# A change to a kernel

A Trainium2 kernel in raw Bass. Each change is traced through the code before it is run; then its result is given, and at the end why.

## The inputs

The reference program's inputs, by name, type and shape:

~~~text
L0_attn_x: float32 [16, 512, 128]
L0_attn_gate_w: float32 [8, 128]
L0_attn_q_w: float32 [128, 128]
L0_attn_k_w: float32 [8, 128, 128]
L0_attn_v_w: float32 [8, 128, 128]
L0_attn_fmq1_w: float32 [16, 16]
L0_attn_fmq2_w: float32 [16, 16]
L0_attn_fmk1_w: float32 [16, 16]
L0_attn_fmk2_w: float32 [16, 16]
L0_attn_norm_w: float32 [16]
L0_attn_o_w: float32 [128, 128]
L0_ffn_lin0_w: float32 [128, 128]
L0_ffn_lin0_b: float32 [128]
L0_ffn_swi1_w1: float32 [128, 128]
L0_ffn_swi1_b1: float32 [128]
L0_ffn_swi1_w2: float32 [128, 128]
L0_ffn_swi1_b2: float32 [128]
L0_ffn_gate_w: float32 [8, 128]
L0_ffn_exp_w1: float32 [8, 128, 128]
L0_ffn_exp_w3: float32 [8, 128, 128]
L0_ffn_exp_w2: float32 [8, 128, 128]
L0_ffn_sh_w1: float32 [128, 256]
L0_ffn_sh_w3: float32 [128, 256]
L0_ffn_sh_w2: float32 [256, 128]
L0_ffn_lin1_w: float32 [128, 128]
L0_ffn_lin1_b: float32 [128]
L0_ffn_swi2_w1: float32 [128, 128]
L0_ffn_swi2_b1: float32 [128]
L0_ffn_swi2_w2: float32 [128, 128]
L0_ffn_swi2_b2: float32 [128]
L0_c: float32 [16, 128]
L0_wmod: float32 [128, 768]
~~~

## The kernel

This version passes the check below. Parts that the changes do not touch are left out, as marked.

~~~python
from contextlib import ExitStack
import concourse.bass as bass
from concourse import mybir
ALU = mybir.AluOpType
ACT = mybir.ActivationFunctionType
AX = mybir.AxisListType
F32 = mybir.dt.float32
F32R = mybir.dt.float32r
BF16 = mybir.dt.bfloat16
U32 = mybir.dt.uint32
I32 = mybir.dt.int32
P = 128
D = 128
NB = 16
S = 512
NT = S // P
TILES = NB * NT
E = 8
TOPA = 2
TOPF = 4
CAP = 256
H = 8
DK = 16
ROW = 2 * D
KV = 3 * P
SUPER = (4, 6, 6)
BLOCKS = tuple(-(-(NT * TOPA * n + E - 1) // 4) * 4 for n in SUPER)
NS = len(SUPER)
B0 = tuple(sum(SUPER[:s]) for s in range(NS + 1))
C0 = tuple(sum(BLOCKS[:s]) for s in range(NS + 1))
NBK = C0[NS]
PAIRS = NBK // 2
SH = 2
EPS = 1e-5
BIG = 1.0e4
LOW = -1.0e30
ZW = 1024
def bcast(ap, shape):
    return ap.to_broadcast(shape) if hasattr(ap, "to_broadcast") else ap.broadcast_to(shape)
def past(eng, semaphore, value):
    if not isinstance(value, int) or value > 0:
        eng.wait_ge(semaphore, value)
def adaln_block(nc, x, gate_wT, q_w, k_w, v_wT, fmT, norm_c, o_wT, lin0, lin0_b, s1w1, s1b1, s1w2, s1b2, fgateT,
                ew1, ew3, ew2, shw1, shw3, shw2, lin1, lin1_b, s2w1, s2b1, s2w2, s2b2, cT, wmod, out):
    ctx = ExitStack()
    with ctx:
        def sb(name, shape, dt=F32):
            return ctx.enter_context(nc.sbuf_tensor(name, shape, dt))
        def sem(name):
            return ctx.enter_context(nc.semaphore(name))
        hs = [nc.dram_tensor(f"routed_rows{s}", [BLOCKS[s] * P, ROW], F32, kind="Internal").ap() for s in range(NS)]
        orow = [nc.dram_tensor(f"attended_rows{s}", [BLOCKS[s] * P, D], F32, kind="Internal").ap() for s in range(NS)]
        gr = nc.dram_tensor("gate_rows", [NB, D], F32, kind="Internal").ap()
        cw = nc.dram_tensor("weight_rows", [NB, E * NT, P], F32, kind="Internal").ap()
        bank = [ctx.enter_context(nc.psum_tensor(f"bank{i}", [P, 512], F32)) for i in range(4)]
        wide = ctx.enter_context(nc.psum_tensor("wide", [P, 4, 512], F32))
        bank += [wide[:, i, :] for i in range(4)]
        PASSES = ((0, 0), (1, 0), (0, 1))
        x_all = sb("x_all", [P, TILES, D])
        hq = sb("hq", [P, TILES, ROW])
        ident = sb("ident", [P, P])
        headm = sb("headm", [P, P])
        parity = sb("parity", [P, 2])
# ... lines 64 to 81 left out
        def pb(name, shape, dt=F32):
            return pa.enter_context(nc.sbuf_tensor(name, shape, dt))
# ... lines 84 to 88 left out
        def kept(name, shape, dt=F32):
            return pp.enter_context(nc.sbuf_tensor(name, shape, dt))
        gst = kept("gst", [P, 2, NT * TOPA, D])
        NV = NT * H + NT
# ... lines 93 to 100 left out
        RT = 4 * NT
# ... lines 102 to 111 left out
        CHUNKS = (2, 4, 4)
        ROWS = tuple(n // c for n, c in zip(BLOCKS, CHUNKS))
# ... lines 114 to 119 left out
        before = wq[:, :, :, :].rearrange("p b e i -> p (b e i)")[:, 0:E * E].rearrange("p (e f) -> p e f", e=E)
        sel127 = logit[:, :, :].rearrange("p t e -> p (t e)")
        slot, first, ends = (wfull[:, :, :].rearrange("q b t -> q (b t)")[:, NBK * i:NBK * i + NBK] for i in range(3))
        which = kept("which", [P, NBK])
# ... lines 124 to 128 left out
        def early(name, shape, dt=F32):
            return ph.enter_context(nc.sbuf_tensor(name, shape, dt))
# ... lines 131 to 149 left out
        def chosen(s0, s1):
            if s0 < 2:
                return selb[:, NT * B0[s0]:NT * B0[s1], :]
            return selb_late[:, NT * (B0[s0] - B0[2]):NT * (B0[s1] - B0[2]), :]
        MASKS = 17 + 2 * NS
        IDENT, HEADM, NW1 = 2, 5, 6 + 6 + 10
        QUARTER = NB // 4
        XB = (0, 1, QUARTER, 2 * QUARTER, 3 * QUARTER, NB)
        NORM = {2: (QUARTER, 2 * QUARTER), 6: (2 * QUARTER, 3 * QUARTER), 10: (3 * QUARTER, NB)}
        COUNT = 5
        CHOOSE, COUNTS, BASES, SEGMENTS = 1, (8,), 11, 15
        TABLE = {1: 17, 2: 34}
        FOLD = (2, 3, 4, 7, 8, 9, 10, 11)
        HIGH, LOWS = 6, 8
        EXPONENT, WEIGHTS = 50, 52
        LINEAR = 60
# ... lines 166 to 183 left out
        s_xT = sem("normalised_turned")
# ... lines 185 to 214 left out
        def scatter(pool, t, k):
            s = sum(t >= NT * b for b in B0[1:])
            pool.indirect_dma_start(hs[s], bass.IndirectOffsetOnAxis(idxs[:, t, k:k + 1], 0), hq[:, t, :], None,
                                    bounds_check=BLOCKS[s] * P - 1, oob_is_err=False).then_inc(s_scat[s], 16)
        def newton(dve, link, var, y, t):
            link(dve.tensor_scalar(y.bitcast(I32), var.bitcast(I32), -0.5, float(0x5f3759df), ALU.mult, ALU.add))
            for _ in range(3):
                link(dve.tensor_tensor(t, y, y, ALU.mult))
                link(dve.scalar_tensor_tensor(out=t, in0=t, scalar=-0.5, in1=var, op0=ALU.mult, op1=ALU.mult))
                link(dve.scalar_tensor_tensor(out=y, in0=t, scalar=1.5, in1=y, op0=ALU.add, op1=ALU.mult))
        def norm_stats(dve, link, mean, stats, var, t):
            link(dve.tensor_tensor(mean, stats[:, :, 1], stats[:, :, 4], ALU.add))
            link(dve.tensor_scalar(mean, mean, 0.5, None, ALU.mult))
            link(dve.tensor_tensor(t, stats[:, :, 1], stats[:, :, 4], ALU.subtract))
            link(dve.tensor_tensor(t, t, t, ALU.mult))
            link(dve.tensor_scalar(t, t, 0.25, EPS, ALU.mult, ALU.add))
            link(dve.tensor_tensor(var, stats[:, :, 2], stats[:, :, 5], ALU.add))
            link(dve.scalar_tensor_tensor(out=var, in0=var, scalar=1.0 / D, in1=t, op0=ALU.mult, op1=ALU.add))
        def tiles_of(lo, hi):
            return slice(NT * lo, NT * hi)
        def views(s0, s1):
            tiles = tiles_of(B0[s0], B0[s1])
            return [v[:, tiles, :] for v in (tw[0], tw[1], tw[3], tw[2], selp, lg)] + [v[:, tiles] for v in ta]
        count = [0]
        def chained(dve, ins):
            count[0] += 1
            ins.then_inc(s_ch, 1)
            dve.wait_ge(s_ch, count[0])
        def choose(dve, s0, s1, part):
# ... lines 244 to 268 left out
        def keep_counts(dve, s, ps):
            one, two, upto, t, prod, pos, m, kept, row = views(s, s + 1)
            size = NT * SUPER[s]
            chained(dve, dve.tensor_copy(pos, ps[:, 0:size * E].rearrange("p (t e) -> p t e", e=E)))
            chained(dve, dve.tensor_copy(upto, ps[:, size * E:2 * size * E].rearrange("p (t e) -> p t e", e=E)))
# ... lines 274 to 288 left out
        def indices(dve, s, k):
            one, two, upto, t, prod, pos, m, kept, row = views(s, s + 1)
            chained(dve, dve.tensor_tensor(prod, (one, two)[k], pos, ALU.mult))
            chained(dve, dve.tensor_reduce(row, prod, AX.X, ALU.add))
            chained(dve, dve.tensor_copy(idxs[:, tiles_of(B0[s], B0[s + 1]), k], row))
            if k:
                dve.sem_inc(s_routed, 1)
# ... lines 296 to 401 left out
        def count_group(pe, s, ps):
            pe.wait_ge(s_selb, min(s, 2) + 1)
            nt = NT * SUPER[s]
            flat = chosen(s, s + 1).rearrange("p t e -> p (t e)")
            for d in range(nt):
                pe.matmul(ps[:, d * E:nt * E], (ones if d else tri)[:, :], flat[:, 0:(nt - d) * E],
                          start=(d == 0), stop=(d == nt - 1), skip_group_check=True)
            for d in range(nt):
                mm = pe.matmul(ps[:, (nt + d) * E:2 * nt * E], ones[:, :], flat[:, 0:(nt - d) * E],
                               start=(d == 0), stop=(d == nt - 1), skip_group_check=True)
            mm.then_inc(s_cnt, 1)
        def routing_sync(sp):
# ... lines 414 to 425 left out
            def zero_rows(s):
                zr = BLOCKS[s] * ROW // ZW
                sp.dma_start(hs[s].rearrange("(p r) w -> p (r w)", p=P)
                             .rearrange("p (r w) -> p r w", w=ZW),
                             zero[:, :, :].to_broadcast([P, zr, ZW])).then_inc(s_z[s], 16)
            sp.wait_ge(s_zero, 1)
            zero_rows(0)
# ... lines 433 to 453 left out
        def routing_gpsimd(pool):
            made = [0]
            def link(ins):
                made[0] += 1
                ins.then_inc(s_mask, 1)
                pool.wait_ge(s_mask, made[0])
            pool.memset(zero[:, :, :], 0.0).then_inc(s_zero, 1)
# ... lines 461 to 465 left out
            link(pool.affine_select(out=hv, in_=hv, compare_op=ALU.is_ge, fill=0.0, base=0,
                                    pattern=[[-DK, H], [0, DK]], channel_multiplier=1))
            link(pool.affine_select(out=hv, in_=hv, compare_op=ALU.is_ge, fill=0.0, base=DK - 1,
                                    pattern=[[DK, H], [0, DK]], channel_multiplier=-1))
            link(pool.memset(sel127[:, :], 0.0))
            link(pool.affine_select(out=sel127[:, :], in_=sel127[:, :], compare_op=ALU.not_equal, fill=1.0,
# ... lines 472 to 497 left out
            pool.wait_ge(s_hqq, SUPER[0])
            pool.wait_ge(s_routed, 1)
            for t in range(NT * SUPER[0]):
                turn, third = divmod(t, 3)
                if third == 0:
                    pool.wait_ge(s_qb, 6 + turn)
                elif third == 1:
                    pool.wait_ge(s_hb, 7 + turn)
                else:
                    pool.wait_ge(s_qp, 8 + turn)
                for k in range(TOPA):
                    scatter(pool, t, k)
            pool.wait_ge(s_mod, 1)
            for s in range(1, NS):
                pool.wait_ge(s_z[s], 16)
            pool.memset(vx[:, :, :, :], 0.0).then_inc(s_vx, 1)
        def routing_scalar(act):
            act.wait_ge(s_cl, 32)
            act.activation(cT_s[:, :], cT_s[:, :], ACT.Silu).then_inc(s_silu, 1)
            act.wait_ge(s_fold, 1)
            act.activation(q1T[:, :], bank[6][:, 0:P], ACT.Copy).then_inc(s_wcopy, 1)
            act.activation(q2T[:, :], bank[6][:, P:2 * P], ACT.Copy).then_inc(s_wcopy, 1)
            act.wait_ge(s_mods, 1)
            def step(i, u, at):
                if at < NB:
                    act.wait_ge(s_xT, i + 1)
                    act.activation(hT[:, u, :], bank[0][:, :], ACT.Identity, bias=mods[:, 0, bass.ds(i, 1)],
                                   scale=mods[:, 1, bass.ds(i, 1)]).then_inc(s_hT, 1)
                if at:
                    act.wait_ge(s_hb, i)
                    act.activation(hq[:, bass.ds((i - 1) * NT, NT), 0:D],
                                   bank[6][:, :].rearrange("p (i d) -> p i d", d=D), ACT.Copy).then_inc(s_hqh, 1)
                if at < NB:
                    act.wait_ge(s_qp, i + 1)
                    past(act, s_qf, i - 1)
                    act.activation(q1s[:, u, :], bank[2 + 2 * u][:, :], ACT.Copy).then_inc(s_q1, 1)
                if i in FOLD:
                    e = FOLD.index(i)
                    act.wait_ge(s_fold, 2 + e)
                    act.activation(kvv[:, e, 0:P], bank[1][:, 2 * P:3 * P], ACT.Copy)
                    act.activation(kvv[:, e, 2 * P:3 * P], bank[1][:, 3 * P:4 * P], ACT.Copy).then_inc(s_wcopy, 1)
                if at:
                    act.wait_ge(s_qb, i)
                    act.activation(hq[:, bass.ds((i - 1) * NT, NT), D:ROW],
                                   bank[7][:, :].rearrange("p (i d) -> p i d", d=D), ACT.Copy).then_inc(s_hqq, 1)
            for i in range(NB + 1):
                if i == NB - 4:
                    act.wait_ge(s_wl, 3)
                step(i, i % 2, i)
                if HIGH <= i < HIGH + 3:
                    if i == HIGH:
                        act.wait_ge(s_wts, 16 * NW1)
                    w, parts = ((w1s, w1p), (w3s, w3p), (w2s, w2p))[i - HIGH]
                    act.activation(parts[:, 0, :, :], w[:, :, :], ACT.Copy).then_inc(s_wh, 1)
        def routing_tensor(pe):
            pe.wait_ge(s_silu, 1)
# ... lines 554 to 564 left out
            def step(i, u, at):
                if at < NB:
                    pe.wait_ge(s_xh, i + 1)
                    past(pe, s_hT, i)
                    for k in range(NT):
                        mm = pe.transpose(bank[0][:, k * P:(k + 1) * P], xh[:, u, k, :], ident[:, :])
                    mm.then_inc(s_xT, 1)
                if at:
                    past(pe, s_lg, i - 1)
# ... lines 574 to 622 left out
        def routing_vector(dve):
            def link(ins):
                chained(dve, ins)
            def stats_of(b):
                if b in XB:
                    dve.wait_ge(s_x[XB.index(b)], 16)
                for t in range(NT * b, NT * b + NT):
                    dve.bn_stats(stats[:, t, :], x_all[:, t, :]).then_inc(s_ch, 1)
                count[0] += NT
            def norm_of(lo, hi):
                tiles = tiles_of(lo, hi)
                dve.wait_ge(s_ch, count[0])
                norm_stats(dve, link, mean[:, tiles], stats[:, tiles, :], ta[0][:, tiles], ta[2][:, tiles])
                newton(dve, link, ta[0][:, tiles], rstd[:, tiles], ta[2][:, tiles])
            def bound_gates():
                for j in (2, 5):
                    link(dve.tensor_scalar(sgn[:, :], mods[:, j, :], 0.0, 2.0, ALU.is_ge, ALU.mult))
                    link(dve.tensor_scalar(sgn[:, :], sgn[:, :], -1.0, None, ALU.add))
                    link(dve.tensor_tensor(mods[:, j, :], mods[:, j, :], sgn[:, :], ALU.mult))
                    link(dve.tensor_scalar(mods[:, j, :], mods[:, j, :], 0.25, None, ALU.max))
                    link(dve.tensor_tensor(mods[:, j, :], mods[:, j, :], sgn[:, :], ALU.mult))
            def mask_features(lo, hi):
                for f in range(lo, hi):
                    ins = dve.tensor_tensor(fm[:, f, :], fm[:, f, :], headm[:, :], ALU.mult)
                ins.then_inc(s_bd, 1)
            stats_of(0)
            norm_of(0, 1)
# ... lines 650 to 657 left out
            def normalise(b, u):
                past(dve, s_xT, b - 1)
                for k in range(NT):
                    t = b * NT + k
                    ins = dve.tensor_scalar(xh[:, u, k, :], x_all[:, t, :], mean[:, bass.ds(t, 1)],
                                            rstd[:, bass.ds(t, 1)], ALU.subtract, ALU.mult)
                ins.then_inc(s_xh, 1)
            def step(i, u, at):
                if at < NB - 1:
                    normalise(i + 1, 1 - u)
                if at:
                    dve.wait_ge(s_lgp, i)
                    dve.tensor_copy(lg[:, bass.ds((i - 1) * NT, NT), :],
                                    bank[1][:, 0:NT * E].rearrange("p (i e) -> p i e", e=E)).then_inc(s_lg, 1)
                if at < NB:
                    dve.wait_ge(s_q1, i + 1)
                    past(dve, s_qb, i - 1)
                    dve.scalar_tensor_tensor(out=qT[:, u, :], in0=bank[3 + 2 * u][:, :], scalar=DK ** -0.5,
                                             in1=q1s[:, u, :], op0=ALU.mult, op1=ALU.mult).then_inc(s_qf, 1)
# ... lines 677 to 766 left out
        PERIOD, GATHER, CHAIN, ROUTE = 10, 18, 10, 33
        J1 = [C0[1] + 38 + PERIOD * b for b in range(NB)]
        assert all(J1[B0[s]] - GATHER >= C0[s + 1] + 3 for s in range(NS))
        SPREAD = 21
        FIRST_LATE = sum(j - 18 < NBK for j in J1)
        def at(step, slot, batches=NB):
            b, rest = divmod(slot - step - J1[0], PERIOD)
            return b if rest == 0 and 0 <= b < batches else None
        def group(step, slot):
            b = at(step + 16, slot)
            return b // 4 if b is not None and b % 4 == 3 else None
        def gate_row(b):
            return jm[:, b % 2 * P:(b % 2 + 1) * P]
        def gated(b):
            return jm[:, (2 + b % 2) * P:(3 + b % 2) * P]
        def load_gate(sp, b):
            if b >= 2:
                sp.wait_ge(s_ow, b - 1)
            else:
                sp.wait_ge(s_ws, 1)
            sp.dma_start(gate_row(b), gr[b].unsqueeze(0).to_broadcast([P, D])).then_inc(s_gl[b % 2], 16)
        def halves_of(b):
            return gst[:, b % 2, :, :].rearrange("p (i s) d -> p i s d", s=TOPA)
        def post_pool(pool, slot):
            for k in range(NT * TOPA):
                b = at(max(k // 2, k - 2) - GATHER, slot)
                if b is not None:
# ... lines 794 to 802 left out
                    pool.indirect_dma_start(gst[:, u, k, :], None, orow[s],
                                            bass.IndirectOffsetOnAxis(idxs[:, t, k % TOPA:k % TOPA + 1], 0),
                                            bounds_check=BLOCKS[s] * P - 1, oob_is_err=False).then_inc(s_g[u], 16)
            b = at(-2, slot)
            if b is not None:
# ... lines 808 to 810 left out
                pool.tensor_tensor(gv[:, :, 1, :].rearrange("p i (h d) -> p i h d", d=DK),
                                   gv[:, :, 0, :].rearrange("p i (h d) -> p i h d", d=DK),
                                   r.unsqueeze(3).to_broadcast([P, NT, H, DK]), ALU.mult).then_inc(s_on, 1)
            b = at(-1, slot)
            if b is not None:
# ... lines 816 to 819 left out
        def post_copies(act, slot):
            b = at(0, slot)
            if b is not None:
                act.wait_ge(s_onT, b + 1)
                act.activation(jt[:, :], bank[3][:, :], ACT.Copy).then_inc(s_onc, 1)
            b = at(9, slot)
            if b is not None:
# ... lines 827 to 836 left out
            if r is not None:
# ... lines 838 to 840 left out
                act.activation(wrow[:, :, :], bank[3][0:E * NT, :].rearrange("q (b t) -> q b t", t=P),
                               ACT.Copy).then_inc(s_wc, 1)
        def post_act(act, slot):
            for half in range(2):
                b = at(half - 10, slot)
                if b is not None:
                    act.wait_ge(s_g[b % 2], 16 * NT * TOPA * (b // 2 + 1))
                    act.wait_ge(s_ws, 1)
                    for k in range(4 * half, 4 * half + 4):
                        ins = act.activation(gst[:, b % 2, k, :], gst[:, b % 2, k, :], ACT.Copy,
                                             scale=wslot[:, b * NT + k // TOPA, k % TOPA:k % TOPA + 1])
                    ins.then_inc(s_gw, 1)
            b = at(-7, slot)
            if b is not None:
# ... lines 855 to 857 left out
            if b is not None:
# ... lines 859 to 861 left out
                for i in range(NT):
                    ins = act.activation(js[:, i * D:(i + 1) * D], x_all[:, b * NT + i, :], ACT.Identity,
                                         bias=offset[:, i:i + 1], scale=inv[:, NT * H + i:NT * H + i + 1])
                ins.then_inc(s_fx, 1)
            r = group(2, slot)
            if r is not None:
# ... lines 868 to 870 left out
            def turn_job(src):
                for i in range(NT):
                    mm = pe.transpose(bank[3][:, i * P:(i + 1) * P], src[:, i, :], ident[:, :])
                return mm
            def by_tile(src):
                return src[:, :].rearrange("p (i d) -> p i d", d=D)
            def product(w, src):
                return pe.matmul(bank[3][:, :], w, src, start=True, stop=True)
# ... lines 879 to 947 left out
        def post_dve(dve, slot):
            def invert(b, lo, hi):
                r = slice(0 if b < NB else NT * H, NV if b else NT * H)
                y, v, t = inv[:, r], var[:, r], tmp[:, r]
                if lo == 1 and 0 < b < NB:
                    dve.wait_ge(s_on, b)
                def link(n, ins):
                    ins.then_inc(s_nc, 1)
                    dve.wait_ge(s_nc, CHAIN * b + n)
                for n in range(lo, hi):
# ... lines 958 to 968 left out
            def route(r, part):
                logits = logit[:, :, :]
                m = top[:, :]
                mb = m.unsqueeze(2).to_broadcast([P, RT, E])
                def link(n, ins):
                    ins.then_inc(s_rk, 1)
                    dve.wait_ge(s_rk, ROUTE * r + n)
                if part == 1:
# ... lines 977 to 1015 left out
            if b is not None:
                v = var[:, 0:NT * H]
                dve.wait_ge(s_gq, b + 1)
                dve.tensor_reduce(v.rearrange("p (i h) -> p i h", h=H),
                                  halves_of(b)[:, :, 1, :].rearrange("p i (h d) -> p i h d", d=DK), AX.X,
                                  ALU.add).then_inc(s_cc, 1)
                dve.wait_ge(s_cc, 2 * b + 1)
                dve.tensor_scalar(v, v, 1.0 / DK, EPS, ALU.mult, ALU.add).then_inc(s_cc, 1)
                dve.wait_ge(s_cc, 2 * b + 2)
            b = at(3, slot)
            if b is not None:
                dve.wait_ge(s_x2, b + 1)
                for i in range(NT):
                    ins = dve.bn_stats(bst[:, i, :], x_all[:, b * NT + i, :])
                ins.then_inc(s_ne, 1)
                dve.wait_ge(s_ne, 2 * b + 1)
                for i in range(NT):
                    ins = dve.bn_aggr(mv[:, i, :], bst[:, i, :])
                ins.then_inc(s_ne, 1)
                dve.wait_ge(s_ne, 2 * b + 2)
                dve.tensor_scalar(var[:, NT * H:NV], mv[:, :, 1], EPS, None, ALU.add).then_inc(s_nv, 1)
# ... lines 1037 to 1049 left out
        def store_weights(sp, r):
            sp.wait_ge(s_wc, r + 1)
            sp.dma_start(cw[4 * r:4 * r + 4].rearrange("b q t -> q b t"), wrow[:, :, :]).then_inc(s_cw, 16)
        s_cb = [sem("weight_rows_loaded0"), sem("weight_rows_loaded1")]
        def rows_of(u, lo, hi):
            return hq[:, (u * E + lo) * NT:(u * E + hi) * NT, 0:D]
        def load_weights(sp, b):
            if b % 4 == 0:
                sp.wait_ge(s_cw, 16 * (b // 4 + 1))
            sp.dma_start(rows_of(1 - b % 2, 0, E),
                         cw[b].unsqueeze(0).to_broadcast([P, E * NT, P])).then_inc(s_cb[b % 2], 16)
        ph = ExitStack()
        def tb(name, shape, dt=F32):
            return ph.enter_context(nc.sbuf_tensor(name, shape, dt))
        rows = tb("rows", [P, 3, 2, ROW])
        k1s = tb("k1s", [P, 2, P])
        vx = tb("vx", [P, 6, H, 2 * DK])
        turned = tb("turned", [P, 3, 2, 2, P])
        qx = tb("qx", [P, 2, 2, 2, P])
        att = tb("att", [P, 2, 4, 2 * P])
        sh = tb("sh", [P, 2, P])
        kf, km, qm, sm = (hq[:, 4 * i:4 * i + 4, 0:D] for i in range(4))
        assert NT * B0[1] >= 16
        oTs = tb("oTs", [P, 2 * P])
        ob = tb("ob", [P, 2, 2, D])
        s_ld = [sem(f"rows_loaded{i}") for i in range(3)]
        s_t = sem("rows_turned")
        s_te = sem("turned_copied")
        s_kv = sem("k_v_products")
        s_ve = sem("k1_v_copied")
        s_vz = sem("first_state_zero")
        s_vx = sem("zeros_between")
        s_kf = sem("k_features")
        s_km = sem("k_features_masked")
        s_kt = sem("k_turned")
        s_kx = sem("k_heads_split")
        s_qm = sem("q_masked")
        s_s = sem("scores_ready")
        s_a = sem("scores_masked")
        s_st = sem("states_ready")
        s_sh = sem("states_masked")
        s_sm = sem("states_summed")
        s_o = sem("attended")
        s_oc = sem("attended_copied")
        s_ot = sem("attended_turned")
        s_oe = sem("attended_rows_ready")
        def k_turned(g):
            t, cols = (B0[1] * NT - 4, slice(D, ROW)) if 2 * g < C0[1] else (B0[1] * NT, slice(0, D))
            return hq[:, t + g % 2 * 2:t + g % 2 * 2 + 2, cols]
        def here(g):
            return 0 <= g < PAIRS
        def is_block(n):
            return 0 <= n < NBK
        ITERATIONS = range(-6, NBK)
        def attention_gpsimd(pool):
            sent = [NT * TOPA * B0[1]]
            def scatters(n):
                for s in range(1, NS):
                    lo, hi = NT * TOPA * B0[s], NT * TOPA * B0[s + 1]
                    begin, end = max(C0[s - 1] - 6, 0), C0[s] - 14
                    while lo <= sent[0] < hi and (sent[0] - lo) * (end - begin) <= (n - begin) * (hi - lo):
                        if sent[0] == lo:
                            pool.wait_ge(s_routed, min(s, 2) + 1)
                            pool.wait_ge(s_z[s], 16)
                        scatter(pool, sent[0] // TOPA, sent[0] % TOPA)
                        sent[0] += 1
# ... lines 1116 to 1124 left out
            def part(g):
                s = sum(2 * g >= c for c in C0[1:])
                return s, g - C0[s] // 2
            def load(g):
                s, i = part(g)
                if i == 0:
                    sp.wait_ge(s_scat[s], 16 * NT * TOPA * SUPER[s])
                if g >= 3:
                    sp.wait_ge(s_t, g - 2)
                sp.dma_start(rows[:, g % 3, :, :], hv[s][i]).then_inc(s_ld[g % 3], 16)
            def store(g):
                sp.wait_ge(s_oe, g + 1)
                s, i = part(g)
                sp.dma_start(ov[s][i], ob[:, g % 2, :, :]).then_inc(s_os[g % 2], 16)
# ... lines 1139 to 1151 left out
        def attention_scalar(act):
            def keep_turned(g):
                act.wait_ge(s_t, g + 1)
                if g >= 3:
                    act.wait_ge(s_kv, 2 * g - 4)
                    act.wait_ge(s_qm, 2 * g - 4)
                act.activation(turned[:, g % 3, :, :, :].rearrange("p k a c -> p (k a c)"), bank[0][:, :],
                               ACT.Copy).then_inc(s_te, 1)
            def keep_products(n):
                act.wait_ge(s_kv, n + 1)
                if n >= 2:
                    act.wait_ge(s_kf, n - 1)
                act.activation(k1s[:, n % 2, :], bank[1][:, 0:P], ACT.Copy)
                if n >= 6:
                    act.wait_ge(s_o, n - 5)
                act.activation(vx[:, n % 6, :, 0:DK], bank[1][:, P:2 * P].rearrange("q (h d) -> q h d", d=DK),
                               ACT.Copy).then_inc(s_ve, 1)
            def split_heads(g):
                act.wait_ge(s_kt, g + 1)
                if g >= 2:
                    act.wait_ge(s_s, 2 * g - 2)
                act.activation(k_turned(g), bank[0][:, 0:2 * P].rearrange("p (a c) -> p a c", c=P), ACT.Copy)
                act.wait_ge(s_te, g + 1)
                for par in range(2):
                    ins = act.activation(qx[:, g % 2, par, :, :], turned[:, g % 3, 1, :, :], ACT.Copy,
                                         scale=parity[:, par:par + 1])
                ins.then_inc(s_kx, 1)
            def mask_k(n):
                if n in C0:
                    act.wait_ge(s_tab, C0.index(n) + 1)
                act.wait_ge(s_kf, n + 1)
                if n >= 4:
                    act.wait_ge(s_st, n - 3)
                act.activation(km[:, n % 4, :], kf[:, n % 4, :], ACT.Copy,
                               scale=kmask[:, n:n + 1]).then_inc(s_km, 1)
            def keep_outputs(g):
                act.wait_ge(s_o, 2 * g + 2)
                if g:
                    act.wait_ge(s_ot, g)
                act.activation(oTs[:, :], bank[2][:, 0:2 * P], ACT.Copy).then_inc(s_oc, 1)
            def output_rows(g):
                act.wait_ge(s_ot, g + 1)
                act.wait_ge(s_kt, min(g + 3, PAIRS))
                if g >= 2:
                    act.wait_ge(s_os[g % 2], 16 * (g // 2))
                act.activation(ob[:, g % 2, :, :].rearrange("p a d -> p (a d)"), bank[0][:, 2 * P:4 * P],
                               ACT.Copy).then_inc(s_oe, 1)
            def linear(n):
                if n == LINEAR:
                    act.wait_ge(s_lt, 1)
                    act.activation(linT[:, :, :], bank[3][:, 0:2 * P].rearrange("p (a c) -> p a c", c=P),
                                   ACT.Copy).then_inc(s_lc, 1)
                for step, pair in ((2, (1, 2)), (4, (4, 5))):
                    if n == LINEAR + step:
                        act.wait_ge(s_lp, step // 2)
                        for i, m in enumerate(pair):
                            act.activation(mat[:, m, :], bank[3][:, i * P:(i + 1) * P], ACT.Copy)
                            ins = act.activation(bias[:, m:m + 1], bank[3][:, 2 * P + i:2 * P + i + 1], ACT.Identity,
                                                 bias=bias[:, m:m + 1])
                        ins.then_inc(s_lin, 1)
            def exponent(n):
                if n == EXPONENT:
                    act.wait_ge(s_e0, 3)
                    act.activation(wslot[:, :, 1], wslot[:, :, 1], ACT.Exp).then_inc(s_e1, 1)
            act.wait_ge(s_vx, 1)
            for n in ITERATIONS:
                h, odd = divmod(n, 2)
                if odd and here(h):
                    keep_outputs(h)
                if is_block(n + 4):
                    mask_k(n + 4)
                if is_block(n + 5):
                    keep_products(n + 5)
                if not odd and here(h + 3):
                    keep_turned(h + 3)
                if odd and here(h + 2):
                    split_heads(h + 2)
                if odd and here(h):
                    output_rows(h)
                exponent(n)
# ... lines 1232 to 1234 left out
        def attention_tensor(pe):
            place = [pe.alloc_register(f"expert{i}") for i in range(4)]
            def turn(g):
# ... lines 1238 to 1244 left out
                for part in range(2):
                    for a in range(2):
                        mm = pe.transpose(bank[0][:, (2 * part + a) * P:(2 * part + a + 1) * P],
                                          rows[:, g % 3, a, part * D:(part + 1) * D], ident[:, :])
                mm.then_inc(s_t, 1)
            def keys_values(n):
                if n in C0:
                    pe.wait_ge(s_tab, C0.index(n) + 1)
                if n % 4 == 0:
                    pe.load(place, expert[0:1, n:n + 4])
                w = pe.snap(place[n % 4], min_val=0, max_val=(E - 1) * KV)
                pe.wait_ge(s_te, n // 2 + 1)
                if n:
                    pe.wait_ge(s_kf, n)
                pe.matmul(bank[1][:, 0:KV], turned[:, n // 2 % 3, 0, n % 2, :], kvw[:, bass.ds(w, KV)], start=True,
                          stop=True).then_inc(s_kv, 1)
            def turn_k(g):
                pe.wait_ge(s_te, min(g + 2, PAIRS))
                for n in (2 * g, 2 * g + 1):
                    pe.wait_ge(s_kf, n + 1)
                    mm = pe.transpose(bank[0][:, n % 2 * P:(n % 2 + 1) * P], kf[:, n % 4, :], ident[:, :])
                mm.then_inc(s_kt, 1)
            def turn_outputs(g):
                pe.wait_ge(s_oc, g + 1)
                pe.wait_ge(s_te, min(g + 4, PAIRS))
                for a in range(2):
                    mm = pe.transpose(bank[0][:, (2 + a) * P:(3 + a) * P], oTs[:, a * P:(a + 1) * P], ident[:, :])
                mm.then_inc(s_ot, 1)
            def scores(n):
                pe.wait_ge(s_kx, n // 2 + 1)
                if n:
                    pe.wait_ge(s_a, n)
                a = n % 2
                for p in range(4):
                    r = slice(32 * p, 32 * p + 32)
                    mm = pe.matmul(wide[:, p, 0:2 * P], k_turned(n // 2)[r, a, :], qx[r, n // 2 % 2, :, a, :],
                                   start=True, stop=True)
                mm.then_inc(s_s, 1)
            def last_ends(n):
                for s in range(1, NS):
                    if n == TABLE[s] + 3 * CHUNKS[s] + 2:
                        pe.wait_ge(s_seg, s + 1)
                        pe.wait_ge(s_tab, s)
                        if s == 1:
                            pe.wait_ge(s_kc, NS - 2)
                        pe.matmul(bank[3][:, 3 * P:3 * P + BLOCKS[s]], sel127[:, :], ends[:, C0[s]:C0[s + 1]],
                                  start=True, stop=True).then_inc(s_last, 1)
            def counts(n):
                for s in range(2, NS):
                    if n == COUNTS[s - 2]:
                        count_group(pe, s, bank[3])
            def linear(n):
                if n == LINEAR:
                    pe.wait_ge(s_wts, 16 * NW1)
                    pe.wait_ge(s_ws, 1)
                    pe.wait_ge(s_tab, NS)
                    pe.transpose(bank[3][:, 0:P], mat[:, 0, :], ident[:, :])
                    pe.transpose(bank[3][:, P:2 * P], mat[:, 3, :], ident[:, :]).then_inc(s_lt, 1)
                for step, pair in ((2, (1, 2)), (4, (4, 5))):
                    if n == LINEAR + step:
                        pe.wait_ge(s_lc, 1)
                        if step == 4:
                            pe.wait_ge(s_lin, 1)
                        for i, m in enumerate(pair):
                            pe.matmul(bank[3][:, i * P:(i + 1) * P], linT[:, m // 3, :], mat[:, m, :], start=True,
                                      stop=True)
                            mm = pe.matmul(bank[3][:, 2 * P + i:2 * P + i + 1], mat[:, m, :],
                                           bias[:, m // 3 * 3:m // 3 * 3 + 1], start=True, stop=True)
                        mm.then_inc(s_lp, 1)
            def states(m):
                if m:
                    pe.wait_ge(s_sh, m)
                pe.wait_ge(s_kf, min(m + 3, NBK))
                pe.wait_ge(s_km, m + 1)
                pe.wait_ge(s_ve, m + 1)
                pe.matmul(bank[1][:, 3 * P:4 * P], km[:, m % 4, :], vx[:, m % 6, :, 0:DK], start=True,
                          stop=True).then_inc(s_st, 1)
            def carried(n):
                if n >= 2:
                    pe.wait_ge(s_oc, n // 2)
                pe.wait_ge(s_sm, n)
                pe.wait_ge(s_qm, n + 1)
                pe.matmul(bank[2][:, n % 2 * P:(n % 2 + 1) * P], sm[:, (n + 3) % 4, :], qm[:, n % 4, :],
                          start=(n % 2 == 0), stop=True, skip_group_check=True)
            def attend(n):
                pe.wait_ge(s_a, n + 1)
                v = vx[:, n % 6, :, :].rearrange("q h c -> q (h c)")
                for par in range(2):
                    for p in range(4):
                        mm = pe.matmul(bank[2][32 * p:32 * p + 32, n % 2 * P:(n % 2 + 1) * P],
                                       v[:, (4 * p + par) * DK:(4 * p + par + 2) * DK],
                                       att[:, n % 2, p, par * P:(par + 1) * P], start=False, stop=True,
                                       skip_group_check=True)
                mm.then_inc(s_o, 1)
            for n in ITERATIONS:
                h, odd = divmod(n, 2)
                if is_block(n + 1):
                    scores(n + 1)
                if is_block(n):
                    attend(n)
                if is_block(n + 2):
                    states(n + 2)
                if is_block(n + 5):
                    keys_values(n + 5)
                if not odd and here(h + 3):
                    turn(h + 3)
                if odd and here(h):
                    turn_outputs(h)
# ... lines 1353 to 1360 left out
        def attention_vector(dve):
            def k_features(n):
                dve.wait_ge(s_ve, n + 1)
                if n >= 4:
                    dve.wait_ge(s_kt, (n - 4) // 2 + 1)
                    dve.wait_ge(s_km, n - 3)
                dve.tensor_tensor(kf[:, n % 4, :], bank[1][:, 2 * P:3 * P], k1s[:, n % 2, :],
                                  ALU.mult).then_inc(s_kf, 1)
            def mask_scores(n):
                dve.wait_ge(s_s, n + 1)
                if n >= 2:
                    dve.wait_ge(s_o, n - 1)
                dve.scalar_tensor_tensor(out=att[:, n % 2, :, :],
                                         in0=reach[:, :, :].rearrange("p a c -> p (a c)").unsqueeze(1)
                                         .to_broadcast([P, 4, 2 * P]),
                                         scalar=endrel[:, n:n + 1], in1=wide[:, :, 0:2 * P],
                                         op0=ALU.is_lt, op1=ALU.mult).then_inc(s_a, 1)
            def mask_states(m):
                dve.wait_ge(s_st, m + 1)
                if m >= 2:
                    dve.wait_ge(s_sm, m - 1)
                dve.tensor_tensor(sh[:, m % 2, :], bank[1][:, 3 * P:4 * P], headm[:, :],
                                  ALU.mult).then_inc(s_sh, 1)
            def sum_state(n):
                dve.wait_ge(s_sh, n + 1)
                dve.wait_ge(s_sm, n)
                if n >= 4:
                    dve.wait_ge(s_o, n - 3)
                dve.scalar_tensor_tensor(out=sm[:, n % 4, :], in0=sm[:, (n + 3) % 4, :], scalar=carry[:, n:n + 1],
                                         in1=sh[:, n % 2, :], op0=ALU.mult, op1=ALU.add).then_inc(s_sm, 1)
            def mask_q(n):
                dve.wait_ge(s_te, n // 2 + 1)
                if n >= 4:
                    dve.wait_ge(s_o, n - 3)
                dve.scalar_tensor_tensor(out=qm[:, n % 4, :], in0=column[:, :], scalar=erel[:, n:n + 1],
                                         in1=turned[:, n // 2 % 3, 1, n % 2, :], op0=ALU.is_lt,
                                         op1=ALU.mult).then_inc(s_qm, 1)
            dve.wait_ge(s_scat[0], 16 * NT * TOPA * SUPER[0])
            dve.memset(sm[:, 3, :], 0.0).then_inc(s_vz, 1)
            dve.wait_ge(s_vz, 1)
            for n in ITERATIONS:
# ... lines 1402 to 1416 left out
        hp = tb("hp", [P, 2, 2, S], F32R)
        s_hh = sem("hidden_high_part")
        s_hl = sem("hidden_parts")
        def parts_of(b):
            u = b % 2
            high, low = (hp[:, u, k, :].rearrange("p (i d) -> p i d", d=D) for k in range(2))
            return h_all[:, b * NT:(b + 1) * NT, :], high, low
        def high_part(pool, b):
            h, high, low = parts_of(b)
            pool.wait_ge(s_h2, b + 1)
            pool.tensor_copy(high, h).then_inc(s_hh, 1)
        def low_part(pool, b):
            h, high, low = parts_of(b)
            pool.wait_ge(s_hh, b + 1)
            pool.tensor_tensor(low, h, high, ALU.subtract).then_inc(s_hl, 1)
        RING = 3
# ... lines 1433 to 1439 left out
        NU = E + SH
        UNITS = NB * NU
        BEHIND = 3
# ... lines 1443 to 1510 left out
            def down(k):
                b, n = divmod(k, NU)
                pe.wait_ge(s_el, k + 1)
                if n == 0 and b:
                    pe.wait_ge(s_yk, b)
                for wk, hk in PASSES:
                    mm = pe.matmul(bank[0][:, :], w2p[:, wk, n, :], epp[:, k % RING, hk, :],
                                   start=(n + wk + hk == 0), stop=(n == NU - 1 and hk == 1))
                mm.then_inc(s_ey, 1)
            def tail(b, n):
                if n == T2:
                    pe.wait_ge(s_yk, b + 1)
                    pe.matmul(bank[7][:, :], mat[:, 4, :], ys[:, :], start=True, stop=True).then_inc(s_t2, 1)
                elif n == T3:
                    pe.wait_ge(s_t2c, b + 1)
                    pe.matmul(bank[7][:, :], mat[:, 5, :], ys[:, :], start=True, stop=True).then_inc(s_t3, 1)
                elif n == T4:
                    pe.wait_ge(s_t4, b + 1)
                    for i in range(NT):
                        mm = pe.transpose(bank[7][:, i * P:(i + 1) * P], t3[:, i * P:(i + 1) * P], ident[:, :])
                    mm.then_inc(s_t5, 1)
# ... lines 1532 to 1540 left out
        def experts_scalar(act):
            def tail(b, n):
                if n == SUM:
                    act.wait_ge(s_ey, NU * b + NU)
                    act.activation(ys[:, :], bank[0][:, :], ACT.Copy).then_inc(s_yk, 1)
                elif n == T2 + 1:
                    act.wait_ge(s_t2, b + 1)
                    act.activation(tg[:, :], bank[7][:, :], ACT.Silu, bias=bias[:, 4:5]).then_inc(s_t2c, 1)
                elif n == T3 + 2:
                    act.wait_ge(s_t3c, b + 1)
                    act.activation(t3[:, :], t2[:, :], ACT.Copy, scale=mods[:, 5, b:b + 1]).then_inc(s_t4, 1)
            for k in range(UNITS + NU):
                b, n = divmod(k, NU)
# ... lines 1554 to 1559 left out
                if 1 <= k <= UNITS:
# ... lines 1561 to 1563 left out
                    act.activation(epp[:, (k - 1) % RING, 0, :], ep[:, (k - 1) % RING, :],
                                   ACT.Copy).then_inc(s_eh, 1)
                post_act(act, NBK + k)
        def experts_vector(dve):
            def tail(b, n):
                if n == T3 + 1:
                    dve.wait_ge(s_t3, b + 1)
                    dve.wait_ge(s_t2c, b + 1)
                    dve.scalar_tensor_tensor(out=t2[:, :], in0=bank[7][:, :], scalar=bias[:, 5:6], in1=tg[:, :],
                                             op0=ALU.add, op1=ALU.mult).then_inc(s_t3c, 1)
                elif n == T4 + 1:
                    dve.wait_ge(s_t5, b + 1)
                    if b >= 2:
                        dve.wait_ge(s_out[b % 2], 16 * (b // 2))
                    dve.tensor_tensor(fin[:, b % 2, :, :], bank[7][:, :].rearrange("p (i d) -> p i d", d=D),
                                      x_all[:, b * NT:(b + 1) * NT, :], ALU.add).then_inc(s_fin, 1)
# ... lines 1580 to 1599 left out
            def _(sp):
                routing_sync(sp)
                attention_sync(sp)
                experts_sync(sp)
            @block.gpsimd
            def _(pool):
                routing_gpsimd(pool)
                attention_gpsimd(pool)
                experts_gpsimd(pool)
            @block.scalar
            def _(act):
                routing_scalar(act)
                attention_scalar(act)
                experts_scalar(act)
            @block.tensor
            def _(pe):
                routing_tensor(pe)
                attention_tensor(pe)
                experts_tensor(pe)
            @block.vector
            def _(dve):
                routing_vector(dve)
                attention_vector(dve)
                experts_vector(dve)
        pp.close()
        pa.close()
def kernel(**inputs):
# ... lines 1627 to 1632 left out
    laid = {
        "x": a["attn_x"], "gate_wT": t(a["attn_gate_w"]), "q_w": a["attn_q_w"], "k_w": a["attn_k_w"],
        "v_wT": t(a["attn_v_w"]),
        "fmT": np.stack([np.tile(t(a[f"attn_fm{n}_w"]), (8, 8)) for n in ("q1", "q2", "k1", "k2")]),
        "norm_c": col(np.tile(a["attn_norm_w"], 8)), "o_wT": t(a["attn_o_w"]),
# ... lines 1638 to 1646 left out
    for name, v in laid.items():
        arrays[f"in_{name}"] = np.ascontiguousarray(v)
        args[name] = nc.dram_tensor(f"in_{name}", v.shape, mybir.dt.from_np(v.dtype), kind="ExternalInput").ap()
    args["out"] = nc.dram_tensor("out_0", (NB, S, D), F32, kind="ExternalOutput").ap()
# ... lines 1651 to 1654 left out
~~~

## The check

Each version is built for the chip and then run in the instruction-level simulator with its race detector on. The run must end, and the outputs must be finite and agree with the reference within bounds. A version can fail by a data race, a semaphore race, a deadlock, NaN or inf, wrong values, a read of memory that it has not written, or a refusal by the build. The simulator fills memory that was never written with NaN and refuses most reads of bytes that still belong to an earlier tile.

## Change 1, to the kernel above

~~~diff
--- before.py
+++ after.py
@@ -510,7 +510,9 @@
             pool.wait_ge(s_mod, 1)
             for s in range(1, NS):
                 pool.wait_ge(s_z[s], 16)
-            pool.memset(vx[:, :, :, :], 0.0).then_inc(s_vx, 1)
+            for par in range(2):
+                ins = pool.tensor_scalar(halves[:, par, :], ident[:, :], parity[:, par:par + 1], None, ALU.mult)
+            ins.then_inc(s_hm, 1)
         def routing_scalar(act):
             act.wait_ge(s_cl, 32)
             act.activation(cT_s[:, :], cT_s[:, :], ACT.Silu).then_inc(s_silu, 1)
@@ -1063,14 +1065,15 @@
             return ph.enter_context(nc.sbuf_tensor(name, shape, dt))
         rows = tb("rows", [P, 3, 2, ROW])
         k1s = tb("k1s", [P, 2, P])
-        vx = tb("vx", [P, 6, H, 2 * DK])
+        halves = tb("halves", [P, 2, P])
+        vx = tb("vx", [P, 6, P])
         turned = tb("turned", [P, 3, 2, 2, P])
         qx = tb("qx", [P, 2, 2, 2, P])
         att = tb("att", [P, 2, 4, 2 * P])
         sh = tb("sh", [P, 2, P])
         kf, km, qm, sm = (hq[:, 4 * i:4 * i + 4, 0:D] for i in range(4))
         assert NT * B0[1] >= 16
-        oTs = tb("oTs", [P, 2 * P])
+        oTs = tb("oTs", [P, 2, 2, P])
         ob = tb("ob", [P, 2, 2, D])
         s_ld = [sem(f"rows_loaded{i}") for i in range(3)]
         s_t = sem("rows_turned")
@@ -1078,7 +1081,7 @@
         s_kv = sem("k_v_products")
         s_ve = sem("k1_v_copied")
         s_vz = sem("first_state_zero")
-        s_vx = sem("zeros_between")
+        s_hm = sem("halves_of_identity")
         s_kf = sem("k_features")
         s_km = sem("k_features_masked")
         s_kt = sem("k_turned")
@@ -1164,8 +1167,7 @@
                 act.activation(k1s[:, n % 2, :], bank[1][:, 0:P], ACT.Copy)
                 if n >= 6:
                     act.wait_ge(s_o, n - 5)
-                act.activation(vx[:, n % 6, :, 0:DK], bank[1][:, P:2 * P].rearrange("q (h d) -> q h d", d=DK),
-                               ACT.Copy).then_inc(s_ve, 1)
+                act.activation(vx[:, n % 6, :], bank[1][:, P:2 * P], ACT.Copy).then_inc(s_ve, 1)
             def split_heads(g):
                 act.wait_ge(s_kt, g + 1)
                 if g >= 2:
@@ -1188,7 +1190,8 @@
                 act.wait_ge(s_o, 2 * g + 2)
                 if g:
                     act.wait_ge(s_ot, g)
-                act.activation(oTs[:, :], bank[2][:, 0:2 * P], ACT.Copy).then_inc(s_oc, 1)
+                act.activation(oTs[:, :, :, :].rearrange("p a h t -> p (a h t)"), bank[2][:, :],
+                               ACT.Copy).then_inc(s_oc, 1)
             def output_rows(g):
                 act.wait_ge(s_ot, g + 1)
                 act.wait_ge(s_kt, min(g + 3, PAIRS))
@@ -1213,7 +1216,6 @@
                 if n == EXPONENT:
                     act.wait_ge(s_e0, 3)
                     act.activation(wslot[:, :, 1], wslot[:, :, 1], ACT.Exp).then_inc(s_e1, 1)
-            act.wait_ge(s_vx, 1)
             for n in ITERATIONS:
                 h, odd = divmod(n, 2)
                 if odd and here(h):
@@ -1267,8 +1269,12 @@
             def turn_outputs(g):
                 pe.wait_ge(s_oc, g + 1)
                 pe.wait_ge(s_te, min(g + 4, PAIRS))
+                if g == 0:
+                    pe.wait_ge(s_hm, 1)
                 for a in range(2):
-                    mm = pe.transpose(bank[0][:, (2 + a) * P:(3 + a) * P], oTs[:, a * P:(a + 1) * P], ident[:, :])
+                    for par in range(2):
+                        mm = pe.matmul(bank[0][:, (2 + a) * P:(3 + a) * P], oTs[:, a, par, :], halves[:, par, :],
+                                       start=(par == 0), stop=(par == 1))
                 mm.then_inc(s_ot, 1)
             def scores(n):
                 pe.wait_ge(s_kx, n // 2 + 1)
@@ -1317,24 +1323,22 @@
                 pe.wait_ge(s_kf, min(m + 3, NBK))
                 pe.wait_ge(s_km, m + 1)
                 pe.wait_ge(s_ve, m + 1)
-                pe.matmul(bank[1][:, 3 * P:4 * P], km[:, m % 4, :], vx[:, m % 6, :, 0:DK], start=True,
+                pe.matmul(bank[1][:, 3 * P:4 * P], km[:, m % 4, :], vx[:, m % 6, :], start=True,
                           stop=True).then_inc(s_st, 1)
             def carried(n):
                 if n >= 2:
                     pe.wait_ge(s_oc, n // 2)
                 pe.wait_ge(s_sm, n)
                 pe.wait_ge(s_qm, n + 1)
-                pe.matmul(bank[2][:, n % 2 * P:(n % 2 + 1) * P], sm[:, (n + 3) % 4, :], qm[:, n % 4, :],
+                pe.matmul(bank[2][:, n % 2 * 2 * P:(n % 2 + 1) * 2 * P].rearrange("p (h t) -> p h t", h=2),
+                          sm[:, (n + 3) % 4, :], qm[:, n % 4, :].unsqueeze(1).to_broadcast([P, 2, P]),
                           start=(n % 2 == 0), stop=True, skip_group_check=True)
             def attend(n):
                 pe.wait_ge(s_a, n + 1)
-                v = vx[:, n % 6, :, :].rearrange("q h c -> q (h c)")
-                for par in range(2):
-                    for p in range(4):
-                        mm = pe.matmul(bank[2][32 * p:32 * p + 32, n % 2 * P:(n % 2 + 1) * P],
-                                       v[:, (4 * p + par) * DK:(4 * p + par + 2) * DK],
-                                       att[:, n % 2, p, par * P:(par + 1) * P], start=False, stop=True,
-                                       skip_group_check=True)
+                for p in range(4):
+                    mm = pe.matmul(bank[2][32 * p:32 * p + 32, n % 2 * 2 * P:(n % 2 + 1) * 2 * P],
+                                   vx[:, n % 6, 32 * p:32 * p + 32], att[:, n % 2, p, :], start=False, stop=True,
+                                   skip_group_check=True)
                 mm.then_inc(s_o, 1)
             for n in ITERATIONS:
                 h, odd = divmod(n, 2)
~~~

### Trace

1. Hunks in order.
- `routing_gpsimd`: the memset of `vx` with `s_vx` becomes two `tensor_scalar` writes to `halves`, with `s_hm` on the second.
- Allocation: `halves` [P,2,P] is new, `vx` shrinks to [P,6,P], and `oTs` grows to [P,2,2,P].
- Semaphores: `s_vx` is gone and `s_hm` is new.
- `keep_products`: the copy into `vx` is dense.
- `keep_outputs`: all 512 columns of bank 2 are copied.
- `attention_scalar`: `act.wait_ge(s_vx, 1)` is removed.
- `turn_outputs`: two transposes become four matmuls into bank 0, with a wait on `s_hm` at g = 0.
- `states`: dense `vx`.
- `carried`: 256 columns of bank 2, with `qm` repeated twice.
- `attend`: four matmuls of 256 columns instead of eight of 128.

2. Does the new algebra give the old rows? Old `attend`, p = 0: for par 0, stationary columns 0:32 were [head 0 | zeros]; for par 1, columns 16:48 were [zeros | head 1]. Rows 0..15 took head 0 with `att[..., 0:P]`, and rows 16..31 took head 1 with `att[..., P:2P]`. New: `vx[:, n % 6, 0:32]` is [head 0 | head 1], moving over all 256 columns. Rows 0..15 × columns 0..127 and rows 16..31 × columns 128..255 are the wanted blocks; the other two are cross terms. For p = 3, columns 96:128 hold heads 6 and 7, so the pattern holds. The cross terms must be dropped later.

3. Are they dropped? `halves[:, par, :]` is `ident` times `parity[:, par]`. The output for tile a is the sum over par and partitions q of `oTs[q, a, par, t] * ident[q, d] * parity[q, par]`, so row d takes the par half that `parity` selects. The definition of `parity` is left out, but `split_heads` scales `qx[:, g % 2, par]` by the same `parity[:, par:par + 1]`, and `scores` places par as the outer half of the 256 columns. So par in the scores and par in the selection agree by construction. Cross terms are finite and meet a factor 0.

4. Does the carried state reach both halves? `carried` writes out [P,2,128] from moving [P,2,128] with a zero step on the middle dimension, which is a legal read. `sm` is built from `sh`, which is masked by `headm`, so each row holds its own head's term, and both halves hold it. The selected half therefore has carried plus attended, once each.

5. Bits of bank 2, by hand. n = 0: `carried(0)` has start=True, so the bits of all four quadrants in the bank are cleared and columns 0:256 are written. `attend(0)` with start=False writes rows 32p..32p+31 over 0:256, where the bits are set, and adds. n = 1: start=False on 256:512, whose bits are clear, overwrites; `attend(1)` adds. n = 2: start=True clears again, after `s_oc` ≥ 1. The Trainium skill's PSUM page describes this idiom: only the first matmul in the bank starts, and later groups on disjoint columns overwrite. The call to `carried` is in left-out lines, but its place is not altered. Last pair, n = 150 and 151: the same columns again. Each matmul moves 256 fp32 columns inside one 2 KiB bank.

6. Can ScalarE's wider read meet a TensorE write? `keep_outputs(g)` waits `s_o` ≥ 2g+2, so all of pair g is finished; the next writer, `carried(2g+2)`, waits `s_oc` ≥ g+1. For g = 0 that is `s_o` 2 and `s_oc` 1. Columns 256:512 of bank 2 have no other visible user during attention; the visible count, linear and post products use bank 3. Left-out lines cannot be checked here.

7. Bank 0 groups. For a = 0, par 0 starts and par 1 adds and stops; then a = 1 starts. That start clears the bank's bits but no data, and the a = 0 group is already closed. The transposes in columns 0:2P are complete writes, so cleared bits do not hurt them. TensorE matmuls run in program order, so nothing falls between the two members of a group. `mm.then_inc(s_ot, 1)` remains on the last.

8. `oTs` ring: ScalarE overwrites it only after `s_ot` ≥ g, and TensorE reads it after `s_oc` ≥ g+1. 512 columns copied into [2,2,128] give the order a, par, t, matching bank columns a·256 + par·128 + t. That is what `turn_outputs` indexes.

9. `vx`: `states` reads `vx[:, m % 6, :]` after `s_ve` ≥ m+1, and `attend(n)` reads slot n % 6. `keep_products(n)` for n ≥ 6 waits `s_o` ≥ n−5; for n = 6, `attend(0)` is done. `attend` waits only `s_a`, but `states(n)` ran earlier on the same engine with `s_ve` ≥ n+1, at iteration n−2. Every column read is written, so the lost zeros are not needed.

10. `halves`: written by GpSimd from SBUF operands with a [P,1] scalar, with no PSUM operand. `s_hm` sits on the second instruction only. Could the first still be running when it fires? The GPSIMD page says each core takes the next instruction as it finishes its own share of the last, and completion joins all eight cores; so the second's completion follows every core's share of the first. First read: `turn_outputs(0)`, behind `s_hm` ≥ 1, and later g follow in TensorE order. No cycle: GpSimd's waits before it are for routing, `s_mod` and `s_z`.

11. What went with `act.wait_ge(s_vx, 1)`? It also gave ScalarE an order after GpSimd's `s_mod` and `s_z[1]`, `s_z[2]` waits. Is that order needed? Per-partition offsets within the tb allocations: `rows` 0–6 KiB, `k1s` 6–7; old `vx` 7–13, `turned` 13–19. New: `halves` 7–8, `vx` 8–11, `turned` 11–17, `qx` 17–21, `att` 21–29, `sh` 29–30, `oTs` 30–32, `ob` 32–34. So `halves` lies inside old `vx`, and the GpSimd write keeps its old guards. New `vx` lies in the old one too, but its first writer is now ScalarE.

12. What orders that first write? `keep_turned(0)` waits `s_t` ≥ 1, hence `rows` loaded, hence `s_scat[0]`, and by GpSimd order the scatters precede the `s_z` waits, so they do not imply them. If `zero` shared bytes with `vx` or `turned`, the zeroing DMAs for s = 1, 2 could still be reading there. The allocation of `zero` and the rest of `routing_sync`, where SP might itself wait for these DMAs before loading `rows`, are left out. No visible line shows an overlap, and none shows the order; this remains the open point.

13. Space: 34 KiB against 35 KiB in this group, so no growth. Shapes of `attend`: stationary [128,32], moving [128,256], output 32 partitions starting at 32p, which are legal column tiles.

14. Weighing: arithmetic, accumulation bits, rings and the new semaphore all close. The riskiest new access is ScalarE's first write of `turned` and `vx` without `s_vx`; `act.wait_ge(s_t, g + 1)` and `act.wait_ge(s_kv, n + 1)` order it after the row loads, while reuse of the zero source's bytes rests on unseen lines. The forecast is a pass; a data race there is the main alternative.

Verdict before the run: it passes the check (chance of passing: 66 in 100).

### Result

The version failed with a data race.

~~~text
RaceCondition: Single-core race (core 0)
WRITE(hp) without proper synchronization with prior op READ(halves) which is PE instruction #3007, but this WRITE is only synchronized with PE instructions through #2999.
Prior Instruction I-12704 :  PE Matmult out=[dt.float32@bank0_set+384:[[512, 128], [1, 128]]] in=[dt.float32@halves_set:[[256, 128], [1, 128]], dt.float32@oTs_set+256:[[512, 128], [1, 128]]] start_tensor_calc=True stop_tensor_calc=False tile_size=(128, 128) tile_position=(0, 0) 
Current Instruction I-1432 :  PL TensorTensor wait:S[hidden_high_part]>=2 out=[dt.float32r@hp_set+1536:[[2048, 128], [1, 512]]] in=[dt.float32@hq_set+1152:[[16384, 128], [256, 4], [1, 128]], dt.float32r@hp_set+1024:[[2048, 128], [1, 512]]] op=AluOpType.subtract  update:S[hidden_parts]++1
~~~

## Trying a fix

The prior operation is a PE read of `halves[:, 0, :]` with `oTs` offset 256 (a = 1, par = 0) in `turn_outputs`; the current one is GpSimd's write in `low_part`. `hp` offset 1536 is u = 1, k = 1, so b = 1, its first such write: bytes 6 to 8 KiB. `hp` likely starts where `rows` did; `k1s` then lies at 6 to 7 and the change's `halves` at 7 to 8. Formerly `vx` slot 0 was there, last read by `attend(150)`; `halves` is read until `turn_outputs(75)`. `low_part` waits only for `s_hh`, and GpSimd is ordered after PE only through #2999, while the read is #3007. The repair can order this write after the last pair. `s_ot` reaches PAIRS = 76 on that pair's final matmul; waiting there moves no tensor.

~~~diff
--- before.py
+++ after.py
@@ -1433,4 +1433,6 @@
             h, high, low = parts_of(b)
             pool.wait_ge(s_hh, b + 1)
+            if b == 1:
+                pool.wait_ge(s_ot, PAIRS)
             pool.tensor_tensor(low, h, high, ALU.subtract).then_inc(s_hl, 1)
         RING = 3
~~~

Every read of `halves` precedes or is the matmul that brings `s_ot` to 76, so the write to `hp` follows all of them, and later batches follow in GpSimd order. A deadlock would need PE's last pair to depend on GpSimd work behind `low_part` for b = 1, unlikely if that call stands in the experts phase. The larger risk is another shifted tensor, `oTs`, `sh` or `ob`, under an unseen expert tensor whose writer lacks a matching wait. Chance of passing: 77 in 100.

The patched version passed the check.

The run confirms that the low part of batch 1 needed an order after TensorE's last reads of `halves`; the patched version was not run on a chip. The patch cures the fault and keeps the whole change. It gives up the overlap of that write with the last `turn_outputs`. Another place is the allocation: `halves` could lie beyond `hp`'s 8 KiB. What the later phase places there is left out. That `hp` starts where `rows` did was a guess at left-out lines, and marked likely.

## Why change 1 failed

The rule that decides the case: a write to reused bytes must be ordered after their last read, and a semaphore orders it only if the wait counts that read or something ordered after it. GpSimd and TensorE run separate instruction streams, so program order gives nothing between them.

Before the change the last TensorE read of these bytes was issued before `turn_outputs(75)`, likely within the part that the later writer's waits already ordered.

On a chip the read could take overwritten bytes: the Trainium skill's overview calls unsynchronised access to the same memory a real hazard. Not run.

The trace in hindsight. Steps 10 and 11 went wrong by stopping early. Step 10 closed `halves` with its writer and its first read, "behind `s_hm` ≥ 1, and later g follow in TensorE order". Step 11 placed `halves` at 7 to 8 KiB and compared it only with what lay there before. No step asked who takes those bytes after the last read.

The printed code points to it, though the lines that reopen the group are left out: `hp = tb("hp", [P, 2, 2, S], F32R)` is 8 KiB from the same helper `tb`, so a reused base covers 7 to 8 KiB. `high_part` waits `s_h2` and `low_part` waits `s_hh`; neither named `s_ot`. What brings `s_h2` is left out; that the write was ordered after TensorE only through #2999 is known from the message.

Step 14 named a data race as the main alternative, but for `vx` and `turned` against the zeroing source in step 12. Its claim that this was the riskiest new access was false: the fault lay in the last reads of `halves`. No run reported that pair, and the patched version has no `s_vx` either. The offsets in step 11 recount correctly.

To carry over. When a change gives a buffer bytes that a later writer reuses, or makes its last read later, find that last read and check that the later writer's waits, directly or through other engines, cover it, not only the first write and first read.
